# A change to a kernel

A Trainium2 kernel in raw Bass. Each change is traced through the code before it is run; then its result is given, and at the end why.

## The inputs

The reference program's inputs, by name, type and shape:

~~~text
L0_attn_x: float32 [4, 1024, 256]
L0_attn_w_qkv: float32 [768, 256]
L0_attn_w_proj: float32 [256, 256]
L0_attn_b_proj: float32 [256]
L0_attn_q_gamma: float32 [16]
L0_attn_q_beta: float32 [16]
L0_attn_k_gamma: float32 [16]
L0_attn_k_beta: float32 [16]
L0_ffn_w_gate: int32 [768, 256]
L0_ffn_w_up: int32 [768, 256]
L0_ffn_w_down: int32 [256, 768]
L1_attn_w_qkv: float32 [256, 768]
L1_attn_w_out: float32 [256, 256]
L1_attn_head_scales: float32 [8]
L1_ffn_norm_weight: float32 [256]
L1_ffn_router_weight: float32 [16, 256]
L1_ffn_router_bias: float32 [16]
L1_ffn_fc1_weight: float32 [12, 1024, 256]
L1_ffn_fc1_bias: float32 [12, 1024]
L1_ffn_fc2_weight: float32 [12, 256, 1024]
L1_ffn_fc2_bias: float32 [12, 256]
L1_ffn_constant_vectors: float32 [2, 256]
~~~

## The kernel

This version passes the check below. Parts that the changes do not touch are left out, as marked.

~~~python
from contextlib import ExitStack
import numpy as np
import concourse.bass as bass
from concourse import mybir
F32 = mybir.dt.float32
BF16 = mybir.dt.bfloat16
I32 = mybir.dt.int32
U32 = mybir.dt.uint32
ALU = mybir.AluOpType
ACT = mybir.ActivationFunctionType
AX = mybir.AxisListType
P = 128
BATCH, SEQ, DIM = 4, 1024, 256
# ... lines 14 to 18 left out
TPK = BLK // P
# ... lines 20 to 30 left out
QK_COLS = 2 * H0 * D0
# ... lines 32 to 40 left out
C_COLS = C_SPARE + TPK
# ... lines 42 to 63 left out
class Alloc:
    def __init__(self, nc, ctx, phase):
        self.nc, self.ctx, self.phase = nc, ctx, phase
        self.sems = []
        ctx.callback(self.clear)
    def sb(self, name, shape, dt=F32):
        return self.ctx.enter_context(self.nc.sbuf_tensor(f"{self.phase}_{name}", shape, dt))
    def ps(self, name, shape, dt=F32):
        return self.ctx.enter_context(self.nc.psum_tensor(f"{self.phase}_{name}", shape, dt))
# ... lines 73 to 80 left out
        self.nc, self.phase, self.end = nc, phase, nc.sbuf_usable_end // 32 * 32
    def sb(self, name, shape, dt=F32):
        self.end -= -(-int(np.prod(shape[1:])) * mybir.dt.size(dt) // 32) * 32
        return self.nc.alloc_sbuf_tensor_at(f"{self.phase}_{name}", shape, dt, offset=self.end)
def phase_qkv0(nc, d, keep, stacks):
    with ExitStack() as ctx:
# ... lines 87 to 107 left out
        vaug = a.sb("vaug", [P, 4, H0, VS0])
# ... lines 109 to 132 left out
        def _(sp):
            sp.dma_start(wT[:], d["L0_wqkvT"].rearrange("(c p) n -> p c n", p=P)).then_inc(w_in, 16)
            def load(b, h):
                if b > 0:
                    sp.wait_ge(v_ready, (b - 1) * TPB + (h + 1) * TPK)
                src = d["xT"][:, bass.ds(b * SEQ + h * BLK, BLK)].rearrange("(c p) n -> p c n", p=P)
                sp.dma_start(xT[:, h], src).then_inc(x_in[h], 16)
            def store(b, h, pieces=1):
                for k in range(pieces):
# ... lines 142 to 145 left out
                    src = parts[:, h].bitcast(F32).rearrange("p s k n -> p (s k) n")[:, :, at]
                    sp.dma_start(dst, src).then_inc(parts_out[h], 16)
# ... lines 148 to 168 left out
            for h in range(2):
                sp.wait_ge(parts_out[h], 16 * (BATCH + 1 + h))
        @block.gpsimd
        def _(pool):
            pool.memset(eps[:], QK0_EPS).then_inc(eps_set, 1)
            pool.memset(vaug[:], 0.0).then_inc(vaug_zero, 1)
            pool.wait_ge(vaug_zero, 1)
            pool.memset(vaug[:, :, :, D0:D0 + 1], 1.0).then_inc(vaug_set, 1)
# ... lines 177 to 194 left out
        def _(pe):
# ... lines 196 to 216 left out
            def turn(b, t):
# ... lines 218 to 247 left out
        def _(act):
# ... lines 249 to 255 left out
            def steps(b, lo, hi):
                for k in range(lo, hi):
# ... lines 258 to 273 left out
                    if k < TPB:
# ... lines 275 to 283 left out
                        act.dma_start(d["v0"][bass.ds(b * SEQ + k * P, P), :],
                                      vaug[:, k % 4].rearrange("p h c -> p (h c)")).then_inc(v_out[k % 4], 16)
# ... lines 286 to 289 left out
        def _(dve):
            half = D0 // 2
            dve.wait_ge(w_in, 16)
            for c in range(CD):
                last = dve.tensor_reduce(wmean[:, c], wT[:, c, 0:QK_COLS].rearrange("p (h c) -> p h c", c=D0),
                                         AX.X, ALU.add)
            last.then_inc(prep, 1)
# ... lines 297 to 299 left out
            for c in range(CD):
                w = wT[:, c, 0:QK_COLS].rearrange("p (h c) -> p h c", c=D0)
                last = dve.tensor_tensor(w, w, wmean[:, c].unsqueeze(2).to_broadcast([P, 2 * H0, D0]), ALU.subtract)
            last.then_inc(centred, 1)
# ... lines 304 to 307 left out
            for g in (gb, gbs):
                last = dve.tensor_scalar(g[:, 0:2], g[:, 0:2], float(D0) ** -0.5, None, ALU.mult)
            last.then_inc(prep, 1)
# ... lines 311 to 365 left out
class Shared:
# ... lines 367 to 370 left out
        def sb(name, kb, shape, dt=F32):
            return nc.alloc_sbuf_tensor_at("x_" + name, shape, dt, offset=top + kb * 1024)
# ... lines 373 to 388 left out
        self.v1 = [sb(f"v1{i}", 16 + 4 * i, [P, TPB, G1, VS1]) for i in range(2)]
# ... lines 390 to 395 left out
    def load_sums(self, sp, d, n):
        tok, i = slice(n * BLK, (n + 1) * BLK), n % 2
        sums = d["att0"].rearrange("g (j r) n -> (g j) r n", r=VS0)
        for c in range(CD):
            heads = slice(c * self.HEADS, (c + 1) * self.HEADS)
            sp.dma_start(self.sums[:, i, c], sums[heads, 0:D0, tok]).then_inc(self.sums_in[i], 16)
# ... lines 402 to 412 left out
class Stacks0:
# ... lines 414 to 426 left out
    def load(self, sp, d, b, hg, what="qkv"):
        tok = bass.ds(b * SEQ, SEQ)
        for name, stack, side, first_blk in (("q", self.q, 0, 0), ("k", self.k, 1, QK_BLK // 2)):
            if name not in what:
                continue
            for s, pair in enumerate(PAIRS1):
                rows = d["halves0"][pair[side] * QK_BLK + first_blk + hg // 2, (hg % 2) * 64:(hg % 2) * 64 + 64, tok]
                for r, heads in enumerate(rows.rearrange("(j r p) n -> r p j n", r=R0, p=D0)[r] for r in range(R0)):
                    at = r * ROWS0 + s * D0
                    sp.dma_start(stack[hg][at:at + D0].bitcast(F32), heads).then_inc(self.qk_in[hg], 16)
        if "v" in what:
            src = d["v0"][tok, hg * G0 * VS0:(hg + 1) * G0 * VS0].rearrange("(t p) c -> p t c", p=P)
            sp.dma_start(self.v[hg][:].rearrange("p t j c -> p t (j c)"), src).then_inc(self.v_in[hg], 16)
def phase_attention0(nc, d, keep, weights, stacks, shared):
    HALVES = SEQ // BLK
    ROUNDS = HALVES * TPB
    UNITS = ROUNDS * G0
# ... lines 444 to 446 left out
    STEPS = HALVES * HALF_STEPS
    GROUPS = BATCH * HG0
# ... lines 449 to 457 left out
    BUFS = HG0
# ... lines 459 to 485 left out
    def quarters_through(k):
        last = units_of(k)[-1] if k >= 0 else -1
# ... lines 488 to 491 left out
    def values_after(k):
        v, end, found = quarters_through(k - 1), quarters_through(k), []
# ... lines 494 to 498 left out
    def copied_after(half):
        end = UNITS // HALVES if half == 0 else 0
# ... lines 501 to 505 left out
    with ExitStack() as ctx:
# ... lines 507 to 520 left out
        PO = a.ps("PO", [P, BLK])
# ... lines 522 to 541 left out
        def _(sp):
# ... lines 543 to 550 left out
            def store(g, half):
                b, hg = g // HG0, g % HG0
                sp.wait_ge(out_copied, g * HALVES + half + 2)
                last = (g, half) == (GROUPS - 1, HALVES - 1)
                sp.dma_start(d["att0"][hg, :, b * SEQ + half * BLK:b * SEQ + (half + 1) * BLK], outT[:, half])\
                  .then_inc(shared.last_stored if last else out_stored[half], 16)
            stacks.load(sp, d, 0, 1)
            rows(0)
            for g in range(GROUPS):
# ... lines 560 to 564 left out
                if g > 0 and (g - 1) // HG0 + 1 < BATCH:
                    sp.wait_ge(pv_done, g * ROUNDS + RING // G0)
                    stacks.load(sp, d, (g - 1) // HG0 + 1, (g - 1) % HG0)
                if g == GROUPS - 2:
                    sp.wait_ge(shares_out, 16)
                    sp.wait_ge(pv_done, g * ROUNDS + RING // G0)
# ... lines 571 to 598 left out
        def _(pool):
# ... lines 600 to 602 left out
            for i in range(BUFS):
                for r in range(R0):
                    pool.dma_start(kst[i][r * ROWS0 + K:r * ROWS0 + KM].bitcast(F32),
                                   ones[:].to_broadcast([HALVES1, PAIRS0, SEQ])).then_inc(ones_set, 16)
            pool.memset(zero[:], 0.0).then_inc(zeroed, 1)
            pool.wait_ge(setup, 1)
            def cut_maxima(u):
# ... lines 610 to 615 left out
                pool.tensor_tensor(mhalves[:, half, :, 1], maxima[:, half], mhalves[:, half, :, 0], ALU.subtract).then_inc(m_cut, 1)
# ... lines 617 to 745 left out
        def _(act):
# ... lines 747 to 756 left out
            def copy_out(g, half):
                act.wait_ge(pv_done, g * ROUNDS + (half + 1) * TPB + RING // G0)
                act.wait_ge(out_stored[half], g * 16 + 16)
                act.activation(outT[:, half], PO[:], ACT.Copy).then_inc(out_copied, 1)
            def unit(g, s):
                act.wait_ge(scores, g * UNITS + s + 1)
                if s % G0 == 0:
                    act.wait_ge(pv_done, g * ROUNDS + s // G0 + 1)
# ... lines 765 to 777 left out
        def _(dve):
# ... lines 779 to 802 left out
            dve.wait_ge(weights.low, len(weights.shapes))
# ... lines 804 to 808 left out
            for c in range(CD):
                dve.wait_ge(shared.weighed, 2 + c)
                dve.tensor_tensor(att2T[:, 1, c], att[:, c], att2T[:, 0, c].bitcast(F32), ALU.subtract).then_inc(shared.weighed, 1)
# ... lines 812 to 815 left out
H1, D1 = 8, 32
G1 = 2
HG1 = H1 // G1
VS1 = 64
HPS = SEQ // BLK
# ... lines 821 to 831 left out
class Layer0Weights:
# ... lines 833 to 838 left out
    def raw_buffers(self, a):
# ... lines 840 to 844 left out
        self.w_in, self.scaled, self.geo_step, self.cut, self.low = (
            a.sem("w_" + n) for n in ("in", "scaled", "geo_step", "cut", "low"))
# ... lines 847 to 852 left out
    def fetch_scales(self, pool, d):
        row = d["L1_attn_head_scales"].rearrange("(o n) -> o n", o=1)
        pool.dma_start(self.hscale[:], row.to_broadcast([P, H1])).then_inc(self.w_in, 16)
    def prepare(self, pool, const, part):
# ... lines 857 to 862 left out
        if part == 1:
            dirs = const[:, C_DIRS:C_DIRS + 24].rearrange("p (h c) -> p h c", c=3)
            wq = [raw["qkv"][:, c, 0:DIM].rearrange("p (h c) -> p h c", c=D1) for c in range(CD)]
            for c in range(CD):
                last = pool.tensor_tensor(geo[:, c], wq[c][:, :, 0:3], dirs, ALU.mult)
            last.then_inc(self.geo_step, 1)
            pool.wait_ge(self.geo_step, 1)
            pool.tensor_tensor(dot[:], geo[:, :, :, 0], geo[:, :, :, 1], ALU.add)
            for c in range(CD):
                q = raw["qkv"][:, c, 0:DIM]
                last = pool.tensor_scalar(q, q, float(1.0 / np.sqrt(D1)), None, ALU.mult)
            last.then_inc(self.geo_step, 1)
# ... lines 875 to 880 left out
            for c in range(CD):
                last = pool.tensor_tensor(geo[:, c], dirs, dot[:, c].unsqueeze(2).to_broadcast([P, H1, 3]), ALU.mult)
            last.then_inc(self.geo_step, 1)
            pool.wait_ge(self.geo_step, 5)
            for c in range(CD):
                last = pool.tensor_tensor(wq[c][:, :, 0:3], wq[c][:, :, 0:3], geo[:, c], ALU.add)
            last.then_inc(self.geo_step, 1)
            pool.wait_ge(self.geo_step, 6)
        if part == 2:
            pool.wait_ge(self.scaled, len(self.WHOLE))
            for n in names:
                pool.tensor_copy(self.halves[n][:, 0], raw[n][:]).then_inc(self.cut, 1)
        for k, n in enumerate(names):
            if part == 3 + k // 2:
                pool.wait_ge(self.cut, k + 1)
# ... lines 896 to 899 left out
def phase_ffn0(nc, d, keep, weights, shared):
    with ExitStack() as ctx:
        a = Alloc(nc, ctx, "c")
        const = keep["const"]
        ident = const[:, C_IDENT:C_IDENT + P]
        bproj = shared.bproj
        wproj, wgate, wup, wdown, wqkv = (weights.halves[name] for name in ("proj", "gate", "up", "down", "qkv"))
        eps, warm = a.sb("eps", [P, 1]), a.sb("warm", [P, 1])
        sums, shares, xin, sums_in, xin_in = shared.sums, shared.shares, shared.xin, shared.sums_in, shared.xin_in
        LATE_TOKENS = slice((BATCH - 1) * SEQ, TOKENS)
        totals = a.sb("totals", [P, SEQ // shared.CUTS])
# ... lines 911 to 919 left out
        x2 = a.sb("x2", [P, 2, TPK, DIM])
        x2T = a.sb("x2T", [P, HALVES1, CD, BLK], F32R)
        stats = a.sb("stats", [P, 2, TPK, 6])
        moments = a.sb("moments", [P, 2, TPK, 2])
# ... lines 924 to 930 stand in the diff
        PO = [a.ps(f"PO{i}", [P, BLK]) for i in range(2)]
        QK = [PG[0], PG[1], PU[0], PU[1]]
        prep, vset = a.sem("prep"), a.sem("vset")
# ... lines 934 to 944 left out
        block = ctx.enter_context(nc.Block())
        @block.sync
        def _(sp):
            def step(b, h):
                if now := lagged(b, h, 0):
# ... lines 950 to 956 left out
                    if n == BLOCKS - HPS:
# ... lines 958 to 963 left out
                if (b, h) == (BATCH - 1, HPS):
                    for i in range(HPS):
                        sp.wait_ge(v_out[i], 16 + 16)
                    sp.wait_ge(halves_out, 16 * (1 + HPS))
                    sp.wait_ge(S["weighed"], BLOCKS)
                    load_keys1(sp, d, 0, shared.q1, shared.k1, shared.q1_in)
                    sp.wait_ge(S["summed1"], BLOCKS * TPK)
                    load_values1(sp, d, 0, shared.v1[0], shared.v1_in)
                if now := lagged(b, h, 2):
# ... lines 973 to 979 stand in the diff
                sp.wait_ge(S["lo_done"], BLOCKS * 4 + k + 1)
                sp.dma_start(d["qk1"].rearrange("(s k) p n -> k p s n", k=4)[k][:, :, TOKENS - BLK:TOKENS], halves[:, :, k])\
                  .then_inc(shared.ffn_stored, 16)
            for s in (x2_out, v_out):
                sp.wait_ge(s[0], 16 * BATCH + 16)
                sp.wait_ge(s[1], 16 * BATCH)
            sp.wait_ge(halves_out, 16 * BLOCKS)
        @block.gpsimd
        def _(pool):
            pool.memset(eps[:], LN_EPS).then_inc(prep, 1)
            for i in range(2):
                last = pool.memset(vaug[:, i], 0.0)
# ... lines 992 to 998 stand in the diff
                    n, i, new = now
                    pool.wait_ge(xin_in[i], b * 16 + 16)
                    pool.tensor_tensor(xin[:, i], xin[:, i], bproj[:].unsqueeze(1).to_broadcast([P, TPK, DIM]),
                                       ALU.add).then_inc(shared.biased, 1)
                if now := lagged(b, h, 1):
                    n, i, new = now
                    for k in range(HC):
                        pool.wait_ge(S["h_high"], n * HC + k + 1)
                        pool.tensor_tensor(hT[:, 1, k], hidden[:, k % 2], hT[:, 0, k].bitcast(F32), ALU.subtract)\
# ... lines 1008 to 1010 left out
        def _(pe):
            def turn(out, src, count):
                for c in range(CD):
                    for t in range(TPK):
                        mm = pe.transpose(out[c][:, t * P:(t + 1) * P], src[:, t, c * P:(c + 1) * P], ident)
# ... lines 1016 to 1097 left out
        def _(act):
# ... lines 1099 to 1106 left out
            def high_halves(n, xT, banks, name):
                for c in range(CD):
                    act.wait_ge(S[name + "_turned"], n * CD + c + 1)
                    act.activation(xT[:, 0, c], banks[c][:], ACT.Copy).then_inc(S[name + "_high"], 1)
            def step(b, h):
                gated = lagged(b, h, 1)
                for k in range(HC):
                    if k == 3 and (now := lagged(b, h, 2)):
                        high_halves(now[0], x2T, TR, "x2")
# ... lines 1116 to 1127 left out
                if now := lagged(b, h, 2):
                    n, i, new = now
                    act.wait_ge(v_out[i], stored(b, h, 2))
                    if n == 0:
# ... lines 1132 to 1138 stand in the diff
                    deviation(0, i, n, "aggr1", "std1")
                    high_halves(n, x1T, PG, "x1")
                if now := lagged(b, h, 1):
                    n, i, new = now
                    deviation(1, i, n, "aggr2", "std2")
                if now := lagged(b, h, 2):
# ... lines 1145 to 1152 stand in the diff
                        act.dma_start(d["qk1"][:, :, tok].rearrange("a p n -> p a n"),
                                      halves[:].rearrange("p s k n -> p (s k) n")).then_inc(halves_out, 16)
            block_pipeline(act, step, LAG)
        @block.vector
        def _(dve):
# ... lines 1158 to 1163 left out
            def moments_of(which, src, n, count, done):
                for t in range(TPK):
                    dve.wait_ge(S[count], n * TPK + t + 1)
                    dve.bn_stats(stats[:, which, t], src[:, t]).then_inc(S["stat" + done], 1)
# ... lines 1168 to 1171 left out
            def norm(which, src, out, n, done, x_done):
# ... lines 1173 to 1175 left out
                for t in range(TPK):
                    dve.tensor_scalar(out[:, t], src[:, t], moments[:, which, t, 0:1], rstd[:, which, t:t + 1],
                                      ALU.subtract, ALU.mult).then_inc(S[x_done], 1)
# ... lines 1179 to 1191 left out
            def step(b, h):
# ... lines 1193 to 1209 left out
                if now := lagged(b, h, 0):
                    n, i, new = now
                    dve.wait_ge(shared.biased, n + 1)
                    for t in range(TPK):
                        dve.wait_ge(S["projected"], n * TPK + t + 1)
                        dve.tensor_tensor(s1[:, t], xin[:, i, t], PO[t % 2][:, 0:DIM], ALU.add).then_inc(S["summed1"], 1)
                    moments_of(0, s1[:], n, "summed1", "1")
                if now := lagged(b, h, 2):
                    n, i, new = now
                    dve.wait_ge(halves_out, n * 16 + 16)
                    for k in range(4):
# ... lines 1221 to 1223 left out
                        dve.tensor_tensor(halves[:, 1, k], QK[k][:], halves[:, 0, k], ALU.subtract)\
# ... lines 1225 to 1229 left out
                for t in range(TPK):
                    if t == TPK // 2 and (other := lagged(b, h, 0)):
                        low_halves(other[0], x1T, [bank[:] for bank in PG], "x1")
                    if now:
                        n, i, new = now
                        dve.wait_ge(S["downed"], n * TPK + t + 1)
                        dve.tensor_tensor(s2[:, t], x1[:, i, t], PO[t % 2][:, 0:DIM], ALU.add).then_inc(S["summed2"], 1)
                if now:
                    moments_of(1, s2[:], now[0], "summed2", "2")
                if now := lagged(b, h, 1):
                    n, i, new = now
                    dve.wait_ge(x2_out[i], stored(b, h, 1))
                    norm(1, s2[:], x2[:, i], n, "2", "x2_done")
# ... lines 1243 to 1246 left out
def load_keys1(sp, d, g, q, k, arrived):
    hg, tok = g % HG1, slice(g // HG1 * SEQ, (g // HG1 + 1) * SEQ)
    for stack, side, first_blk in ((q, 0, 0), (k, 1, 2)):
# ... lines 1250 to 1259 stand in the diff
SLOTS = E * CAP
SUM_ROWS = TOKENS + CAP
NOWHERE = float(2 * SLOTS)
class Routed:
    def __init__(self, nc, ctx):
        a = Alloc(nc, ctx, "r")
# ... lines 1266 to 1272 left out
        sp.dma_start(self.x3[:, n * TPK:(n + 1) * TPK].rearrange("p t c -> p (t c)"),
                     d["sums1"][n * BLK:(n + 1) * BLK, :].rearrange("(p t) c -> p (t c)", p=P)).then_inc(self.sums_in[n], 16)
class Routing:
# ... lines 1276 to 1283 stand in the diff
    VARIANCE, ROOTS, DEVIATION = 18, 20, 21
    NORM = 22
    TURN = (24, 26)
# ... lines 1287 to 1301 stand in the diff
        a = Alloc(nc, ctx, "e")
        self.tokens, self.PM, self.max_taken, self.entry = tokens, PM, max_taken, entry
        self.iota = const[:, C_IOTA:C_IOTA + E]
        self.sums = [weights.w1[:, p].rearrange("p i (c n) -> p i c n", n=BLK) for p in range(2)]
        self.shares = [weights.w2[:, p].rearrange("p (i c h) n -> p i c (h n)", i=HPS, c=CD) for p in range(2)]
        self.x3T = self.shares
        self.x2 = a.sb("x2", [P, HPS, TPK, DIM])
        self.totals = a.sb("totals", [P, HPS, G1 * BLK // P])
# ... lines 1310 to 1315 left out
        self.before = a.sb("before", [P, P], BF16)
# ... lines 1317 to 1324 left out
        self.scaled, self.logits, self.below, self.expd, self.prob = (
            a.sb(n, [P, TPB, E]) for n in ("scaled", "logits", "below", "expd", "prob"))
# ... lines 1327 to 1336 left out
        self.sums_in = [a.sem(f"sums_in{i}") for i in range(HPS)]
        self.shares_in = [a.sem(f"shares_in{i}") for i in range(HPS)]
        self.x2_in = [a.sem(f"x2_in{i}") for i in range(HPS)]
        self.totals_in = [a.sem(f"totals_in{i}") for i in range(HPS)]
        self.totals_made = [a.sem(f"totals_made{i}") for i in range(HPS)]
        self.shares_out = [a.sem(f"shares_out{i}") for i in range(HPS)]
# ... lines 1343 to 1414 left out
    def send_sums(self, sp, outT, g, half):
        b, hg = g // HG1, g % HG1
        if g > 0:
            sp.wait_ge(self.shares_out[half], 16 * g)
        for j in range(G1):
            rows = slice(j * P // G1, (j + 1) * P // G1)
            sp.dma_start(self.totals[rows, half], outT[j * VS1 + D1:j * VS1 + D1 + 1, half]).then_inc(self.totals_in[half], 16)
        if b > 1:
            sp.wait_ge(self.projected, (b - 1) * HPS)
        for j in range(G1):
            to = (hg * G1 + j) * D1
            sp.dma_start(self.sums[b % 2][to % P:to % P + D1, half, to // P], outT[j * VS1:j * VS1 + D1, half])\
              .then_inc(self.sums_in[half], 16)
    def store_shares(self, sp, d, g, half):
        sp.wait_ge(self.totals_made[half], g + 1)
        b, hg = g // HG1, g % HG1
        heads, tok = slice(hg * G1, (hg + 1) * G1), slice(b * SEQ + half * BLK, b * SEQ + (half + 1) * BLK)
        sp.dma_start(d["shares1"][heads, tok].rearrange("h (c n) -> h c n", n=self.CUTS), self.totals[:, half])\
          .then_inc(self.shares_out[half], 16)
    def load_shares(self, sp, d, g, half):
        b, hg = g // HG1, g % HG1
# ... lines 1436 to 1438 left out
        heads, tok = slice(hg * G1, (hg + 1) * G1), slice(b * SEQ + half * BLK, b * SEQ + (half + 1) * BLK)
        share = d["shares1"][heads, tok].unsqueeze(1).to_broadcast([G1, D1, BLK])
        to = hg * G1 * D1
        sp.dma_start(self.shares[b % 2][to % P:to % P + G1 * D1, half, to // P], share).then_inc(self.shares_in[half], 16)
    def load_tokens(self, pool, d, b):
        if b > 0:
# ... lines 1445 to 1453 stand in the diff
            pe.matmul(spare[:, 0:P], ident, ident, start=True, stop=True)
    def multiply(self, pe, ident, spare, u, k):
        start, count = self.UNITS[u]
        b = start // TPB
        n = self.block_at(u, k, self.PROJECT)
        if n is not None:
            self.fill(pe, ident, spare, "project", n)
            out = self.bank("project", n)
# ... lines 1462 to 1464 left out
            self.free(pe, "project", n)
            for t in range(TPK):
                for c in range(CD):
                    mm = pe.matmul(out[:, t // 2, t % 2 * DIM:(t % 2 + 1) * DIM],
                                   self.sums[b % 2][:, n % HPS, c, t * P:(t + 1) * P],
# ... lines 1470 to 1472 left out
        if n is not None:
            self.fill(pe, ident, spare, "turn", n)
            out = self.bank("turn", n)
            pe.wait_ge(self.x3_done, (n + 1) * TPK)
            self.free(pe, "turn", n)
# ... lines 1478 to 1504 left out
    def activate(self, act, u, k):
# ... lines 1506 to 1520 left out
        if n is not None:
            act.wait_ge(self.x3_turned, n + 1)
            act.activation(self.x3T[b % 2][:, n % HPS], self.bank("turn", n)[:], ACT.Copy)\
               .then_inc(self.max_taken[self.entry["turn", n] % 2], 1)
# ... lines 1525 to 1530 left out
    def choose(self, dve, u, k):
# ... lines 1532 to 1539 left out
        for c in range(CD):
            n = self.block_at(u, k - c, self.WEIGH_LAST if u == len(self.UNITS) - 1 else self.WEIGH)
            if n is not None:
                i = n % HPS
                if c == 0:
                    dve.wait_ge(self.sums_in[i], self.SUM_DMAS * HG1 * (b + 1))
                    dve.wait_ge(self.shares_in[i], 16 * HG1 * (b + 1))
                sums = self.sums[b % 2][:, i, c]
                dve.tensor_tensor(sums, sums, self.shares[b % 2][:, i, c], ALU.mult).then_inc(self.weighed, 1)
        for i, first in enumerate(self.STATS[:len(self.blocks(u))]):
            if first <= k < first + 2:
# ... lines 1551 to 1553 left out
                for t in (2 * (k - first), 2 * (k - first) + 1):
                    dve.bn_stats(self.stats[:, n % HPS * TPK + t], self.x2[:, n % HPS, t]).then_inc(self.stat, 1)
        n = self.block_at(u, k, self.PROJECT)
        if n is not None:
            dve.wait_ge(self.x2_in[n % HPS], 16 * (b + 1))
            dve.wait_ge(self.projected, n + 1)
            x2 = self.x2[:, n % HPS].rearrange("p (k t) c -> p k (t c)", k=2)
            dve.tensor_tensor(x2, x2, self.bank("project", n)[:], ALU.add)\
               .then_inc(self.max_taken[self.entry["project", n] % 2], 1)
# ... lines 1563 to 1595 left out
        if part := self.part_at(u, k):
# ... lines 1597 to 1599 left out
            dve.tensor_tensor(self.scaled[:, these],
                              self.bank("logits", u, i)[:, 0, ts[0] * E:(ts[-1] + 1) * E].rearrange("p (t e) -> p t e", e=E),
                              self.rroots[:, 1, these].unsqueeze(2).to_broadcast([P, len(ts), E]), ALU.mult)\
               .then_inc(self.max_taken[self.entry["logits", u, i] % 2], 1)
        if k == self.CHOICE + 1:
# ... lines 1605 to 1609 left out
            dve.tensor_reduce(self.top[:, us], self.logits[:, us], AX.X, ALU.max).then_inc(step, 1)
        if k == self.CHOICE + 2:
            past(2)
            dve.tensor_tensor(self.below[:, us], self.logits[:, us], tiles(self.top[:, us]), ALU.subtract).then_inc(step, 1)
# ... lines 1614 to 1632 left out
        if k == self.CHOICE + 9:
            for t in range(lo + count // 2, lo + count):
                last = dve.max_index(self.besti[:, t], self.best[:, t], self.prob[:, t])
            last.then_inc(step, 1)
# ... lines 1637 to 1690 left out
    def prepare(self, pool, const):
# ... lines 1692 to 1694 left out
        for i in range(4):
            last = pool.memset(self.scan[i][:], 0.0)
        last.then_inc(self.prep, 1)
# ... lines 1698 to 1712 left out
FFN = 1024
FC = FFN // P
class ExpertWeights:
    def __init__(self, nc, ctx):
        a = Alloc(nc, ctx, "w")
        self.w1 = a.sb("w1", [P, 2, CD, FFN])
# ... lines 1719 to 1721 left out
        self.w1_in = [a.sem(f"w1_in{i}") for i in range(2)]
        self.w2_in = [a.sem(f"w2_in{i}") for i in range(2)]
    def load_up(self, eng, d, one, i):
        eng.dma_start(self.w1[:, i], d["L1_ffn_fc1T"][one].rearrange("o (c p) f -> p (o c) f", p=P))\
           .then_inc(self.w1_in[i], 16)
        eng.dma_start(self.b1[:, i], d["L1_ffn_fc1_biasT"][one].rearrange("o p c -> p (o c)")).then_inc(self.w1_in[i], 16)
    def load_down(self, eng, d, one, i):
        eng.dma_start(self.w2[:, i], d["L1_ffn_fc2T"][one].rearrange("o (c p) n -> p (o c) n", p=P))\
           .then_inc(self.w2_in[i], 16)
        eng.dma_start(self.b2[:, i], d["L1_ffn_fc2_bias"][one].to_broadcast([P, DIM])).then_inc(self.w2_in[i], 16)
def experts(nc, ctx, d, keep, weights, tokens, banks):
# ... lines 1733 to 1736 left out
    a, over = Alloc(nc, ctx, "f"), Overlay(nc, "f")
    ident = keep["const"][:, C_IDENT:C_IDENT + P]
    w1, w2, b1, b2 = weights.w1, weights.w2, weights.b1, weights.b2
# ... lines 1740 to 1754 left out
    w1_high, w1_low = (over.sb(f"w1_{half}", [P, CD, FFN], F32R) for half in ("high", "low"))
    x_in = [a.sem(f"x_in{i}") for i in range(2)]
    turned, x_high, x_low, w1_cut, w1_done, w2_cut, w2_done, h_ready, h_done, h_cut, h_left, y_ready, y_done = (
        a.sem(n) for n in ("turned", "x_high", "x_low", "w1_cut", "w1_done", "w2_cut", "w2_done", "h_ready", "h_done",
# ... lines 1759 to 1770 left out
    def is_first(s, i):
        return first(s) and i == 0
# ... lines 1773 to 1798 left out
    def tensor(pe):
        def turn(s, i):
# ... lines 1801 to 1808 left out
        def up(s, i):
            n = s * 2 + i
            pe.wait_ge(x_low, (n + 1) * CD)
            pe.wait_ge(w1_done, n + 1)
# ... lines 1813 to 1844 left out
        pe.wait_ge(w1_cut, 1)
# ... lines 1846 to 1878 left out
    def gpsimd(pool):
        pool.sem_inc(y_free, 2)
        def add(src, index):
            pool.indirect_dma_start(out=d["sums1"], out_offset=bass.IndirectOffsetOnAxis(ap=index.bitcast(U32), axis=0),
                                    in_=src, in_offset=None, bounds_check=SUM_ROWS - 1, oob_is_err=True,
# ... lines 1884 to 1890 left out
        pool.wait_ge(tokens.x3_out, 16 * (BLOCKS - HPS))
        pool.wait_ge(tokens.last_x3_out, 16 * HPS)
        for n in range(MLPS):
# ... lines 1894 to 1901 left out
                pool.sem_inc(pool_seen, 1)
                add(y[:, i, t], to[:, i, t:t + 1])
            pool.wait_ge(sent, 16 * ((n + 1) * (ST + 1) - (n == 0)))
# ... lines 1905 to 1910 stand in the diff
                dve.wait_ge(arrived, times)
                dve.tensor_copy(high, w).then_inc(cut, 1)
            def leave_low():
                dve.wait_ge(cut, n + 1)
                dve.tensor_tensor(low, w, high.bitcast(F32), ALU.subtract).then_inc(done, 1)
# ... lines 1916 to 1925 left out
        spare = keep["const"][:, C_SPARE:C_SPARE + ST]
        def numbers(n):
            return keep["const"][:, bass.ds(C_IOTA + E_MLP + n if isinstance(n, int) else dve.snap(n + (C_IOTA + E_MLP)), 1)]
# ... lines 1929 to 1936 left out
            dve.wait_ge(y_ready, n * ST + t + 1)
            dve.tensor_tensor(y[:, i, t], b2[:, i], PY[t % 2][:], ALU.add).then_inc(y_done, 1)
        def body(s, i):
# ... lines 1940 to 1951 stand in the diff
                    sums(n - 1, 1 - i, t)
            dve.wait_ge(y_free, n + 1)
            destinations(x[:, i], numbers(n), share[:], far[:], coef[:, i], to[:, i], name_step, n, to_ready)
            for f in range(FC):
                dve.wait_ge(h_cut, n * FC + f + 1)
                dve.tensor_tensor(h_low[:, f], h[:, f % 4], h_high[:, f].bitcast(F32), ALU.subtract)\
                   .then_inc(h_left, 1)
# ... lines 1959 to 1965 stand in the diff
    x3 = tokens.x3
    eps = over.sb("eps", [P, 1])
    warm = over.sb("warm", [P, 1])
    stats = over.sb("stats", [P, TILES, 6])
    moments = over.sb("moments", [P, TILES, 2])
    std = over.sb("std", [P, TILES])
    rstd = over.sb("rstd", [P, TILES])
    shift = over.sb("shift", [P, TILES])
# ... lines 1974 to 1976 left out
    def tiles(n):
        return slice(n * TPK, (n + 1) * TPK)
    def sync(sp):
        for n in range(BLOCKS):
            pieces = 2 if n == BLOCKS - 1 else 1
            for k in range(pieces):
                at = slice(k * TPK // pieces, (k + 1) * TPK // pieces)
# ... lines 1984 to 2001 left out
    def vector(dve):
        dve.memset(eps[:], LN_EPS).then_inc(prep, 1)
        def measure(n):
            dve.wait_ge(tokens.sums_in[n], 16)
# ... lines 2006 to 2022 left out
def phase_layer1(nc, d, keep, weights, tokens, shared):
    K = len(PAIRS1) * D1
    KM = K + HALVES1
    BUFS = HG1
    GROUPS = BATCH * HG1
    RING = 8
    SBANKS, MTILES = 3, 2
    STEP_LIST = [(qt, kh) for qt in range(TPB) for kh in range(qt // TPK + 1)]
    ROUND_LIST = [(half, kt) for half in range(HPS) for kt in range((half + 1) * TPK)]
    STEPS, ROUNDS = len(STEP_LIST), len(ROUND_LIST)
    UNITS = ROUNDS * G1
# ... lines 2034 to 2052 left out
        return sum(G1 for i in range(r + 1) if DIAGONAL[i])
# ... lines 2054 to 2056 left out
    TICKS = Routing.ORIGINS[-1] + Routing.SCATTER + Routing.BEHIND + 2 * TPK
# ... lines 2058 to 2063 left out
    for T in range(TICKS):
# ... lines 2065 to 2069 left out
    with ExitStack() as ctx:
        a = Alloc(nc, ctx, "d")
        const = keep["const"]
        ident = const[:, C_IDENT:C_IDENT + P]
        qst = [shared.q1] + [a.sb(f"qst{i}", [P, G1, SEQ], F32R) for i in range(1, BUFS)]
        kst = [shared.k1] + [a.sb(f"kst{i}", [P, G1, SEQ], F32R) for i in range(1, BUFS)]
        vst = shared.v1 + [a.sb(f"vst{i}", [P, TPB, G1, VS1]) for i in range(2, BUFS)]
        probs = a.sb("probs", [P, RING, BLK])
        outT = a.sb("outT", [P, HPS, BLK])
        mx = a.sb("mx", [P, G1, TPB, HPS])
# ... lines 2080 to 2086 left out
        PO = a.ps("PO", [P, BLK])
# ... lines 2088 to 2094 left out
            a.sem(n) for n in ("m_step", "m_cut", "m_turned", "m_copied", "rows_in"))
        scores, exped, masked, pv_done, out_copied = (
            a.sem(n) for n in ("scores", "exped", "masked", "pv_done", "out_copied"))
# ... lines 2098 to 2104 stand in the diff
            q0 = max(half * BLK, kt * P)
            return q0, (half + 1) * BLK - q0
        def keys(qt, kh):
            return min(BLK, (qt + 1) * P - kh * BLK)
        @block.sync
        def _(sp):
            def load(g):
                hg = g % BUFS
                load_keys1(sp, d, g, qst[hg], kst[hg], q_in[hg])
                load_values1(sp, d, g, vst[hg], v_in[hg])
# ... lines 2115 to 2119 left out
            def sums(g, half):
                sp.wait_ge(out_copied, g * HPS + half + 2)
                route.send_sums(sp, outT, g, half)
# ... lines 2123 to 2126 left out
            route.load_weights(sp, d)
            for g in range(GROUPS):
                if g > 0:
                    sums(g - 1, 1)
                    route.load_shares(sp, d, g - 1, 0)
                    route.store_shares(sp, d, g - 1, 1)
# ... lines 2133 to 2135 left out
                if g > 0:
                    route.load_shares(sp, d, g - 1, 1)
                if g + BUFS - 1 < GROUPS:
# ... lines 2139 to 2156 stand in the diff
            experts_sp(sp)
            combine_sp(sp)
        @block.tensor
        def _(pe):
# ... lines 2161 to 2179 left out
            def values(g, r):
# ... lines 2181 to 2188 left out
                if kt == 0:
                    pe.wait_ge(out_copied, g * HPS + half + 1)
# ... lines 2191 to 2274 left out
        def _(act):
# ... lines 2276 to 2280 left out
            def copy_out(g, half):
                act.wait_ge(pv_done, g * ROUNDS + HALF_ROUNDS[half] + RING // G1)
                if g > 0:
                    act.wait_ge(route.sums_in[half], g * route.SUM_DMAS)
                    act.wait_ge(route.totals_made[half], g)
                act.activation(outT[:, half], PO[:], ACT.Copy).then_inc(out_copied, 1)
            def unit(g, s):
                w = queries(*ROUND_LIST[s // G1])[1]
                act.wait_ge(scores, g * UNITS + s + 1)
                if s % G1 == 0:
                    act.wait_ge(pv_done, g * ROUNDS + s // G1 + 1)
# ... lines 2292 to 2312 left out
        def _(dve):
# ... lines 2314 to 2325 left out
            def minus_max(g):
# ... lines 2327 to 2335 left out
                dve.tensor_tensor(mhalves[:, 1], minus[:], mhalves[:, 0], ALU.subtract).then_inc(m_cut, 1)
# ... lines 2337 to 2341 left out
            for T in range(TICKS):
                if now := maximum_at(T):
                    take(*now)
                    if now[1] == STEPS - 1:
                        minus_max(now[0])
                g, i = T // ROUNDS, T % ROUNDS
                if g < GROUPS and i == (LATE_TOTALS[0] if g < GROUPS - 1 else 9):
# ... lines 2349 to 2354 stand in the diff
            combine_dve(dve)
def program(nc, d):
    d["shares0"] = nc.dram_tensor("shares0", [H0, TOKENS], F32).ap()
    d["sums1"] = nc.dram_tensor("sums1", [SUM_ROWS, DIM], F32).ap()
    d["shares1"] = nc.dram_tensor("shares1", [H1, TOKENS], F32).ap()
    d["halves0"] = nc.dram_tensor("halves0", [HALVES1 * QK_BLK, P, TOKENS], F32).ap()
    with ExitStack() as ctx:
        keep = {"const": ctx.enter_context(nc.sbuf_tensor("const", [P, C_COLS], F32))}
        shared = Shared(nc, ctx)
        with ExitStack() as layer0:
            weights = Layer0Weights(nc, layer0)
            with ExitStack() as attention:
                stacks = Stacks0(nc, attention, shared)
                phase_qkv0(nc, d, keep, stacks)
                phase_attention0(nc, d, keep, weights, stacks, shared)
            phase_ffn0(nc, d, keep, weights, shared)
        with ExitStack() as layer1:
            weights = ExpertWeights(nc, layer1)
            tokens = Routed(nc, layer1)
            phase_layer1(nc, d, keep, weights, tokens, shared)
# ... lines 2375 to 2418 left out
~~~

## The check

Each version is built for the chip and then run in the instruction-level simulator with its race detector on. The run must end, and the outputs must be finite and agree with the reference within bounds. A version can fail by a data race, a semaphore race, a deadlock, NaN or inf, wrong values, a read of memory that it has not written, or a refusal by the build. The simulator fills memory that was never written with NaN and refuses most reads of bytes that still belong to an earlier tile.

## Change 1, to the kernel above

~~~diff
--- before.py
+++ after.py
@@ -924,7 +924,7 @@
         std = a.sb("std", [P, 2, TPK])
         rstd = a.sb("rstd", [P, 2, TPK])
         halves = a.sb("halves", [P, HALVES1, 4, BLK])
-        vaug = a.sb("vaug", [P, 2, TPK, H1, VS1])
+        vaug = a.sb("vaug", [P, 2, HG1, TPK, G1, VS1])
         TR = [a.ps(f"TR{i}", [P, BLK]) for i in range(2)]
         PG = [a.ps(f"PG{i}", [P, BLK]) for i in range(2)]
         PU = [a.ps(f"PU{i}", [P, BLK]) for i in range(2)]
@@ -973,7 +973,7 @@
                     n, i, new = now
                     tok = slice(n * BLK, (n + 1) * BLK)
                     sp.wait_ge(S["x2_done"], (n + 1) * TPK)
-                    sp.dma_start(d["x2"][tok, :].rearrange("(t p) c -> p t c", p=P), x2[:, i])\
+                    sp.dma_start(d["x2"][tok, :].rearrange("(p t) c -> p (t c)", p=P), x2[:, i].rearrange("p t c -> p (t c)"))\
                       .then_inc(x2_out[i] if n < BLOCKS - 1 else shared.ffn_stored, 16)
             block_pipeline(sp, step, LAG)
             for k in range(4):
@@ -992,7 +992,7 @@
             last.then_inc(vset, 1)
             pool.wait_ge(vset, 1)
             for i in range(2):
-                last = pool.memset(vaug[:, i, :, :, D1:D1 + 1], 1.0)
+                last = pool.memset(vaug[:, i].rearrange("p g t j c -> p (g t j) c")[:, :, D1:D1 + 1], 1.0)
             last.then_inc(prep, 1)
             def step(b, h):
                 if (now := lagged(b, h, 0)) and not now[2]:
@@ -1132,7 +1132,8 @@
                         act.wait_ge(prep, PREP)
                     for t in range(TPK):
                         act.wait_ge(S["v_ready"], n * TPK + t + 1)
-                        act.activation(vaug[:, i, t, :, 0:D1], PO[t % 2][:, 0:DIM].rearrange("p (h c) -> p h c", h=H1),
+                        act.activation(vaug[:, i, :, t, :, 0:D1],
+                                       PO[t % 2][:, 0:DIM].rearrange("p (g j c) -> p g j c", g=HG1, j=G1),
                                        ACT.Copy).then_inc(S["v_copied"], 1)
                 if now := lagged(b, h, 0):
                     n, i, new = now
@@ -1145,8 +1146,8 @@
                     n, i, new = now
                     tok = slice(n * BLK, (n + 1) * BLK)
                     act.wait_ge(S["v_copied"], (n + 1) * TPK)
-                    act.dma_start(d["v1"][tok, :].rearrange("(t p) c -> p t c", p=P),
-                                  vaug[:, i].rearrange("p t h c -> p t (h c)"))\
+                    act.dma_start(values1(d, n // HPS)[:, :, i].rearrange("g p c -> p g c"),
+                                  vaug[:, i].rearrange("p g t j c -> p g (t j c)"))\
                        .then_inc(v_out[i] if n < BLOCKS - 1 else shared.ffn_stored, 16)
                     if n < BLOCKS - 1:
                         act.wait_ge(S["lo_done"], (n + 1) * 4 + 4)
@@ -1250,10 +1251,11 @@
         for s, pair in enumerate(PAIRS1):
             rows = d["qk1"][pair[side] * 4 + first_blk + hg // 2, (hg % 2) * 64:(hg % 2) * 64 + 64, tok]
             sp.dma_start(stack[s * D1:(s + 1) * D1].bitcast(F32), rows.rearrange("(j p) n -> p j n", p=D1)).then_inc(arrived, 16)
+def values1(d, b):
+    return d["v1"][b * SEQ:(b + 1) * SEQ, :].rearrange("(g p i) c -> g p i c", g=HG1, p=P)
 def load_values1(sp, d, g, v, arrived):
-    hg, tok = g % HG1, slice(g // HG1 * SEQ, (g // HG1 + 1) * SEQ)
-    src = d["v1"][tok, hg * G1 * VS1:(hg + 1) * G1 * VS1].rearrange("(t p) c -> p t c", p=P)
-    sp.dma_start(v[:].rearrange("p t j c -> p t (j c)"), src).then_inc(arrived, 16)
+    src = values1(d, g // HG1)[g % HG1]
+    sp.dma_start(v[:].rearrange("p t j c -> p (t j c)"), src.rearrange("p i c -> p (i c)")).then_inc(arrived, 16)
 E_COPY, E_CONST, E_MLP = 1, 2, 4
 MLPS = E - E_MLP
 TOP_K = 2
@@ -1276,8 +1278,8 @@
     UNITS = [(0, TPB), (TPB, TPB), (2 * TPB, TPB), (3 * TPB, TPK), (3 * TPB + TPK, TPK)]
     ORIGINS = [48, 96, 144, 185]
     STEPS = 20
-    TICKS = 62
-    WEIGH, WEIGH_LAST = (8, 12), (1,)
+    TICKS = 63
+    WEIGH, WEIGH_LAST = (7, 11), (1,)
     PROJECT = (10, 14)
     STATS = (11, 15)
     AGGR = (16, 17)
@@ -1287,15 +1289,15 @@
     SEND_COPY = 24
     LOGITS = (27, 28, 29, 30)
     CHOICE = LOGITS[-1]
-    EXPS, RANKS = 33, 42
-    SCATTER = 46
+    EXPS, RANKS = 33, 43
+    SCATTER = 47
     BEHIND = SCATTER - SEND_COPY
     LAST_PE = {11: (10,), 31: (24,), 32: (CHOICE,), RANKS + 1: (RANKS,)}
     LAST_ACT = {24: (20,), 25: (22,), 26: (23,), 33: (24,), EXPS + BEHIND: (EXPS,)}
-    LAST_DVE = {20: (1, 2), 23: (10, 11, 12, 16, 18, 19), 24: (21,)}
+    LAST_DVE = {12: (1, 2), 23: (10, 11, 12, 16, 18, 19), 24: (21,)}
     LAST_DVE.update(zip(range(SCATTER, SCATTER + BEHIND), zip(range(SEND_COPY, SCATTER))))
     LAST_POOL = dict(zip(range(SCATTER + BEHIND, SCATTER + BEHIND + 2 * TPK), zip(range(SCATTER, SCATTER + 2 * TPK))))
-    FILLS = {("project", 6): 26, ("project", 7): 24, ("logits", 3, 0): 5, ("turn", 7): 8, ("logits", 4, 0): 5}
+    FILLS = {("project", 6): 26, ("project", 7): 15, ("logits", 3, 0): 5, ("turn", 7): 8, ("logits", 4, 0): 5}
     LEAD = TPB // 2
     SCAN_AT = [LEAD, LEAD, LEAD, LEAD, 2 * LEAD + TPB]
     def __init__(self, nc, ctx, const, weights, tokens, PM, max_taken, entry):
@@ -1445,9 +1447,11 @@
             pool.wait_ge(self.x3_done, b * TPB)
         for i in range(HPS):
             tok = slice(b * SEQ + i * BLK, b * SEQ + (i + 1) * BLK)
-            pool.dma_start(self.x2[:, i], d["x2"][tok, :].rearrange("(t p) c -> p t c", p=P)).then_inc(self.x2_in[i], 16)
-    def wait_weights_free(self, sp, b):
+            pool.dma_start(self.x2[:, i].rearrange("p t c -> p (t c)"),
+                           d["x2"][tok, :].rearrange("(p t) c -> p (t c)", p=P)).then_inc(self.x2_in[i], 16)
+    def wait_sums_free(self, sp, b):
         sp.wait_ge(self.projected, (b + 1) * HPS)
+    def wait_shares_free(self, sp, b):
         sp.wait_ge(self.logits_ready, self.parts_through(b if b + 1 < BATCH else len(self.UNITS) - 1))
     def fill(self, pe, ident, spare, *name):
         for i in range(self.FILLS.get(name, 0)):
@@ -1905,6 +1909,11 @@
             pool.sem_inc(y_free, 1)
             if n == 0:
                 add_plain(0)
+    def cut_first(dve):
+        dve.wait_ge(weights.w1_in[0], 32)
+        dve.tensor_copy(w1_high[:], w1[:, 0]).then_inc(w1_cut, 1)
+        dve.wait_ge(w1_cut, 1)
+        dve.tensor_tensor(w1_low[:], w1[:, 0], w1_high[:].bitcast(F32), ALU.subtract).then_inc(w1_done, 1)
     def vector(dve):
         def cut_weights(w, high, low, arrived, times, cut, done, n):
             def take_high():
@@ -1940,12 +1949,12 @@
             n = s * 2 + i
             cuts = (cut_weights(w1[:, i], w1_high[:], w1_low[:], weights.w1_in[i], (s + 1) * 32, w1_cut, w1_done, n)
                     + cut_weights(w2[:, i], w2_high[:, i], w2_low[:, i], weights.w2_in[i], (s + 1) * 32, w2_cut, w2_done, n))
-            if is_first(s, i):
-                for cut in cuts:
-                    cut()
             for c in range(CD):
                 dve.wait_ge(x_high, n * CD + c + 1)
                 dve.tensor_tensor(xT[:, 1, c], TR[c][:], xT[:, 0, c].bitcast(F32), ALU.subtract).then_inc(x_low, 1)
+            if is_first(s, i):
+                for cut in cuts[2:]:
+                    cut()
             for t in range(ST):
                 if not is_first(s, i):
                     cuts[t]()
@@ -1959,7 +1968,7 @@
         over_experts(dve, body, plain_destinations)
         for t in range(ST):
             sums(MLPS - 1, (MLPS - 1) % 2, t)
-    return sync, tensor, scalar, gpsimd, vector, over.end
+    return sync, tensor, scalar, gpsimd, vector, cut_first, over.end
 def combine(nc, ctx, d, tokens, end):
     a, over = Alloc(nc, ctx, "g"), Overlay(nc, "g")
     over.end = end
@@ -2098,7 +2107,7 @@
         route = Routing(nc, ctx, const, weights, tokens, PM, max_taken, entry)
         banks = ([PM[0][:, c] for c in range(CD)], [PM[1][:, 0], PM[1][:, 1], PS[0][:], PS[1][:]],
                  [PS[2][:, 0:DIM], PO[:, 0:DIM]])
-        experts_sp, experts_pe, experts_act, experts_pool, experts_dve, end = experts(nc, ctx, d, keep, weights, tokens, banks)
+        experts_sp, experts_pe, experts_act, experts_pool, experts_dve, cut_first, end = experts(nc, ctx, d, keep, weights, tokens, banks)
         combine_sp, combine_act, combine_dve = combine(nc, ctx, d, tokens, end)
         block = ctx.enter_context(nc.Block())
         def queries(half, kt):
@@ -2139,18 +2148,22 @@
                     if g > 0:
                         sp.wait_ge(pv_done, g * ROUNDS + RING // G1)
                     load(g + BUFS - 1)
+                if g == GROUPS - 3:
+                    route.wait_sums_free(sp, BATCH - 2)
+                    weights.load_up(sp, d, bass.ds(0, 1), 0)
+                if g == GROUPS - 1:
+                    route.wait_shares_free(sp, BATCH - 2)
+                    weights.load_down(sp, d, bass.ds(0, 1), 0)
                 route.store_shares(sp, d, g, 0)
             route.load_shares(sp, d, GROUPS - 1, 0)
             sums(GROUPS - 1, 1)
             route.store_shares(sp, d, GROUPS - 1, 1)
             route.load_shares(sp, d, GROUPS - 1, 1)
-            route.wait_weights_free(sp, BATCH - 2)
-            weights.load_up(sp, d, bass.ds(0, 1), 0)
-            weights.load_down(sp, d, bass.ds(0, 1), 0)
             for n in range((BATCH - 1) * HPS, BLOCKS):
                 sp.wait_ge(route.x3_done, (n + 1) * TPK)
                 tokens.store(sp, d, n, tokens.last_x3_out)
-            route.wait_weights_free(sp, BATCH - 1)
+            route.wait_sums_free(sp, BATCH - 1)
+            route.wait_shares_free(sp, BATCH - 1)
             weights.load_up(sp, d, bass.ds(1, 1), 1)
             weights.load_down(sp, d, bass.ds(1, 1), 1)
             sp.wait_ge(route.scattered, 16 * TOP_K * TILES)
@@ -2349,6 +2362,8 @@
                     route.invert_totals(dve, g, 0)
                 if 0 < g <= GROUPS and i == (LATE_TOTALS[1] if g < GROUPS else 2):
                     route.invert_totals(dve, g - 1, 1)
+                if T == GROUPS * ROUNDS + 2:
+                    cut_first(dve)
                 for u, k in Routing.at(T, Routing.LAST_DVE):
                     route.choose(dve, u, k)
             experts_dve(dve)
~~~

### Trace

1. Hunks in order.
- `vaug` becomes `[P, 2, HG1, TPK, G1, VS1]`, the same element count.
- The `d["x2"]` store goes to `(p t)` rows.
- The ones memset and the ACT copy follow the new `vaug` axes.
- The `d["v1"]` store and `load_values1` go through `values1`.
- Routing constants change: TICKS 63, WEIGH (7, 11), RANKS 43, SCATTER 47, `LAST_DVE` key 20 to 12, project-7 fills 24 to 15.
- The x2 load follows the new rows. `wait_weights_free` is split in two.
- `cut_first` is added on DVE. The first expert's body keeps only `cuts[2:]`, placed after `x_low`. `experts` returns one more value.
- SP loads w1 slot 0 at g=13 and w2 slot 0 at g=15. DVE calls `cut_first` at T=192+2.

2. Does `vaug` still hold the right values? Head h = g*2+j, and `PO` columns split `(g j c)` as 4*2*32 = 256. The output `vaug[:, i, :, t, :, 0:D1]` is [128, 4, 2, 32] with steps 512, 64, 1: partition plus three free dims, the same shape as the input. ScalarE may read PSUM and write SBUF. The memset view has 4*4*2 = 32 rows of 64 and writes column 32 of each. Every element is first zeroed by `pool.memset(vaug[:, i], 0.0)`, and `pool.wait_ge(vset, 1)` orders the two memsets.

3. Does the v1 round trip agree? A batch has 1024 rows = 4 g * 128 p * 2 i, each row 512 wide. The store for block n takes `[:, :, i]` and writes [128, 4, 512] from `(t j c)` = 4*2*64 = 512. The load takes `[g%HG1]`, giving [128, 2*512] into `v` = 8*2*64 = 1024. Half i lands at t = 4i..4i+3, and token t*128+p keeps partition p. Dim 0 on SBUF is the partition on both sides, as the Trainium skill requires of a DMA operand.

4. Is the region written before the load? Group 0 reads all of batch 0, from blocks 0 and 1. SP waits `v_out[i], 16 + 16` for both i before the early load. The final `v_out` waits of 16*4+16 for i=0 and 16*4 for i=1 imply an initial 16, so 32 covers blocks 0 and 1. Block 7 signals `shared.ffn_stored`. The producer of each half is unchanged, and blocks write disjoint rows. Closed.

5. x2: token t*128+p of a block is stored at row p*4+t, and `load_tokens` reads `(p t)` of the same 512 rows into `x2[:, i]`. Store and load are inverses. No other printed reader of `d["x2"]` exists.

6. Is the w1 slot 0 load too early? `sums[0]` is `w1[:, 0]`, used by batches 0 and 2; batch 3 uses slot 1. At g=13 SP waits `projected` >= (2+1)*2 = 6, so blocks 0..5 are projected. PE's reads are finished, and DVE's in-place weighing comes before them. Nothing printed writes slot 0 as sums again.

7. Can that wait deadlock SP? Rounds per group are 4+8 = 12. Unit 2 has origin 144 and projects at T=154 and 158. Its last shares, group 11 half 1, are loaded by SP in g=12. At g=13 SP has already passed the g=12 sums. The only SP work behind the wait is `store_shares(13, 0)` and later, which block 5 does not need. No cycle.

8. w2 slot 0: `shares[0]` and `x3T[0]` share it. At g=15 SP waits `logits_ready` for `parts_through(2)`; unit 2's logits are at 144+30 = 174, in g=14. Weighing of batch 2 and ACT's x3T copies precede those matmuls. Batch 3 uses `shares[1]`. The work queued behind is `store_shares(15, 0)` and later, which unit 2's logits do not need. Closed. Each slot gets two DMAs, 32 in all, as `cut_first` and `cut_weights` expect; the wait is for the full count.

9. WEIGH (7, 11): unit 0 weighs block 0 at T=55 and block 1 at T=59. Block 0 needs `load_shares(3, 0)`, issued after `sums(3, 1)`, whose copy needs `pv_done` 36+12+4 = 52, real rounds through 47. Block 1 needs `load_shares(3, 1)`, behind group 4 half 0, `pv_done` 48+4+4 = 56, rounds through 51. Both precede the DVE wait. `invert_totals(3, 1)` is at `LATE_TOTALS[1]`, whose value is left out; an i of at most 11 puts it before the weighing, because inversion comes before `choose` in a tick. Unit 3 weighs block 6 at 192; `invert_totals(15, 0)` is at i=9, T=189.

10. Block 7's weighing moves to T=185+12 = 197, steps 1 and 2, which are c=0 and c=1 with `WEIGH_LAST` 1. Its totals are inverted at T=194, so SP can store and load the shares. Could PE at offset 11 hold up something DVE needs first? PE waits at T=196 for weighing 7, while DVE before 197 needs only projection 6, which PE does at T=195. `weighed` increments stay in order: block 6 at 192 and 193, block 7 at 197. The move shortens PE's stall.

11. RANKS and SCATTER: BEHIND = 47-24 = 23. `LAST_DVE` maps 47..69 to 24..46, a complete range. `LAST_POOL` is 70..77 to 47..54. Phase TICKS = 185+47+23+8 = 263, so the last pool tick, 262, is inside. Routing TICKS = 47+16 = 63. PE's last ranks step sits at 44, after unit 3's at 43. Bank entries are built in left-out lines. FILLS only count dummy matmuls.

12. `cut_first` at T=194: who else has the bytes of `w1_high` and `w1_low`? They are 8 KiB each, the last buffers of an overlay taken down from the top of SBUF. The overlay's top also covers `shared.q1`, `k1` and `v1`, last used by groups 12 and 13; which attention buffers lie under these two depends on left-out lines. The inversion of (15, 1) just before depends on `outT` (15, 1), hence on the last `pv_done`, so attention reads are over. Whether some routing buffer lies under the overlay depends on left-out allocations; the verdict does not rest on it.

13. Semaphores around the cut: `w1_cut` and `w1_done` get one increment each for n=0. `cuts[0]` and `cuts[1]` are skipped only for the first expert, and n=1 then waits for 2. Inside `cut_first` the DVE read after write of `w1_high` is covered by `dve.wait_ge(w1_cut, 1)`, needed because VectorE order alone does not make it safe. `cuts[2:]` is w2's high then low, with its own wait. Could its later place deadlock? `x_low` precedes it; `up` needs `x_low` and `w1_done`, neither needing w2. DVE input w1 and output are SBUF, with the dtypes of the old cut. The tuple gains one name on both sides.

14. The final loads into slot 1 still wait for both conditions with BATCH-1.

15. Layouts, counts and the schedule close. The riskiest new access is DVE's early write of `w1_high`; its input closes at `dve.wait_ge(weights.w1_in[0], 32)` and its place after attention at the `invert_totals(dve, g - 1, 1)` before it. What remains is the unseen overlay layout. The forecast is a pass.

Verdict before the run: it passes the check (chance of passing: 77 in 100).

### Result

The version passed the check. It also gave the right result on a Trainium2 chip.

## Why change 1 passed

A near version produced NaN or inf:

~~~text
NonfiniteError: v1 has 131072 nan elements, 100%
~~~

From that version to this one:

~~~diff
--- before.py
+++ after.py
@@ -1147,5 +1147,5 @@
                     tok = slice(n * BLK, (n + 1) * BLK)
                     act.wait_ge(S["v_copied"], (n + 1) * TPK)
-                    act.dma_start(values1(d, b)[:, :, i].rearrange("g p c -> p g c"),
+                    act.dma_start(values1(d, n // HPS)[:, :, i].rearrange("g p c -> p g c"),
                                   vaug[:, i].rearrange("p g t j c -> p g (t j c)"))\
                        .then_inc(v_out[i] if n < BLOCKS - 1 else shared.ffn_stored, 16)
~~~

The easiest place to break was the batch index of the lagged v1 store. Block `n` is stored two blocks behind the step's `(b, h)`, so the batch must come from `n`. `values1(d, n // HPS)[:, :, i]` does that: blocks 0 and 1 fill i = 0 and 1 of batch 0, and `load_values1` reads them with `values1(d, g // HG1)[g % HG1]`.

The near version used `values1(d, b)`. Its message counts 131072 NaN elements, 100%. One group's load is 128 × 2 × 512 = 131072 elements, exactly that count. The likely read is group 0's: with a lag of two blocks and `HPS` of two, `b` is already 1 when block 0 is stored, so batch 0's rows are never written and hold the simulator's NaN fill. `lagged` is left out, so the exact step values are inferred.

The semaphores could not show this. `v_out[i]` counts the stores, wherever they land, and the wait of `16 + 16` is met either way.

The deciding rule comes from the code: store and load must name the same DRAM rows. The NaN fill is the checker's. No chip run of the near version is shown; there the load would take whatever those rows held.

The trace in hindsight. The forecast was right. Steps 3 and 4 decided the v1 round trip: half `i`, partition and group agree, and both stores precede the first load. Step 3 did not test the batch argument `n // HPS` against the step's `b`, the very point on which the near version failed; step 4 only asserted that "blocks write disjoint rows". Steps 8, 9 and 11 leaned on left-out lines (`parts_through`, `LATE_TOTALS`, the bank entries), step 12 on the overlay layout, and step 13 on the order inside `cuts`. The simulator pass settles these for the checker; the chip run gave the right result once, which does not prove every ordering there.

To carry over. When a pipelined store's DRAM address is rewritten, derive every index from the lagged block number, not the step's loop variables, and compare the rows with those the reader loads; a satisfied completion count does not show where the data landed.
